# A change to a kernel

A Trainium2 kernel in raw Bass. Each change is traced through the code before it is run; then its result is given, and at the end why.

## The inputs

From the reference program:

~~~python
kernel_name = 'mk_audio_tower_d2_tok_audfeat512_r4_128af0'
~~~

The reference program's inputs, by name, type and shape:

~~~text
x: float32 [64, 125, 128]
L0_tok_Wl: float32 [124, 128]
L0_tok_bl: float32 [124]
L0_tok_bias: float32 [128]
L0_tok_Wc: float32 [512, 128, 31]
L0_tok_bc: float32 [512]
L0_tok_W2: float32 [128, 512]
L0_tok_b2: float32 [128]
L0_attn_wq: complex64 [8, 16, 16]
L0_attn_wk: complex64 [8, 16, 16]
L0_attn_wv: complex64 [8, 16, 16]
L0_attn_w1: complex64 [128, 128]
L0_attn_w2: complex64 [128, 128]
L0_attn_gn_scale: float32 [128]
L0_attn_gn_bias: float32 [128]
L0_ffn_Wg: float32 [128, 8]
L0_ffn_W1: float32 [8, 128, 512]
L0_ffn_b1: float32 [8, 512]
L0_ffn_W2: float32 [8, 512, 128]
L0_ffn_b2: float32 [8, 128]
L1_attn_Wq: float32 [128, 512]
L1_attn_Wkv: float32 [128, 1024]
L1_attn_Wo: float32 [512, 128]
L1_attn_mu: float32 [2, 8, 64]
L1_attn_gamma: float32 [128]
L1_attn_beta: float32 [128]
L1_ffn_gate_w: float32 [128, 16]
L1_ffn_gate_b: float32 [16]
L1_ffn_shared_w1: float32 [128, 192]
L1_ffn_shared_b1: float32 [192]
L1_ffn_shared_w2: float32 [96, 128]
L1_ffn_shared_b2: float32 [128]
L1_ffn_shared_act: float32 [5]
L1_ffn_expert_w1: float32 [16, 128, 192]
L1_ffn_expert_b1: float32 [16, 192]
L1_ffn_expert_w2: float32 [16, 96, 128]
L1_ffn_expert_b2: float32 [16, 128]
L1_ffn_expert_act: float32 [16, 5]
~~~

## The kernel

This version passes the check below. Parts that the changes do not touch are left out, as marked.

~~~python
import math
from contextlib import ExitStack
import numpy as np
import concourse.bass as bass
from concourse import mybir
F32 = mybir.dt.float32
F32R = mybir.dt.float32r
U32 = mybir.dt.uint32
ALU = mybir.AluOpType
ACT = mybir.ActivationFunctionType
AX = mybir.AxisListType
NB, T, C = 64, 125, 128
# ... lines 13 to 16 left out
S = T - KT + 1
SP = S + 1
GB = 4
NG = NB // GB
N = GB * SP
# ... lines 22 to 27 left out
E1, FI = 16, 96
# ... lines 29 to 46 left out
    for first, end in zip(starts, ends):
# ... lines 48 to 51 left out
        def sb(name, shape, dt=F32):
            return ctx.enter_context(nc.sbuf_tensor("a_" + name, shape, dt))
        def pb(name):
            return ctx.enter_context(nc.psum_tensor("a_" + name, [128, 512], F32))
        def sem(name):
            signals.append(sems.enter_context(nc.semaphore("a_" + name)))
            return signals[-1]
# ... lines 59 to 68 left out
        EARLY, HELD = (6, 4, 4), 4
# ... lines 70 to 87 left out
        at = [0]
# ... lines 89 to 101 left out
        at[0] = 0
# ... lines 103 to 115 left out
        s_raw = [sem(f"raw_in{s}") for s in range(WS)]
# ... lines 117 to 126 left out
        s_cmm, s_zc, s_ez, s_rz, s_z, s_omm, s_h = (
            sem("z_time"), sem("z_copied"), sem("z_exp"), sem("z_relu"), sem("z"), sem("out_product"),
            sem("h"))
# ... lines 130 to 561 left out
    def __init__(self, nc, ctx, sems, signals, name, ident, eps, p_t, p_x, rows=SP, tiles=GB):
        def sb(n, shape):
            return ctx.enter_context(nc.sbuf_tensor(f"{name}_{n}", shape, F32))
        def sem(n):
            signals.append(sems.enter_context(nc.semaphore(f"{name}_{n}")))
            return signals[-1]
        self.nc, self.ident, self.eps, self.p_t, self.p_x, self.rows, self.tiles = nc, ident, eps, p_t, p_x, rows, tiles
# ... lines 569 to 576 left out
        self.s_hg, self.s_t1, self.s_stats, self.s_mv = sem("hg"), sem("to_rows"), sem("stats"), sem("mean_var")
        self.s_held = sem("dve_waits")
        self.s_var, self.s_rstd, self.s_xn, self.s_t2, self.s_xT = (
            sem("var_eps"), sem("rstd"), sem("xn"), sem("to_columns"), sem("xT"))
    def copy_in(self, dve, g, src, view=lambda ap: ap):
        dve.wait_ge(self.s_t1, g)
        self.nc.vector.tensor_copy(view(self.hg[:, :]), src).then_inc(self.s_hg, 1)
    def to_rows(self, pe, g):
        pe.wait_ge(self.s_hg, g + 1)
        pe.wait_ge(self.s_xn, g)
        for n in range(self.tiles):
            last = self.nc.tensor.transpose(self.p_t[0:self.rows, n * 128:(n + 1) * 128],
                                            self.hg[:, n * self.rows:(n + 1) * self.rows], self.ident[:, :])
        last.then_inc(self.s_t1, 1)
    def statistics(self, dve, g, rows=None):
# ... lines 592 to 604 left out
    def inverse_root(self, pool, g):
        pool.wait_ge(self.s_var, g + 1)
        self.nc.gpsimd.tensor_tensor(self.rstd[:, :], self.var[:, :], self.power[:, :], ALU.pow).then_inc(self.s_rstd, 1)
# ... lines 608 to 615 left out
    def to_columns(self, pe, g):
        pe.wait_ge(self.s_xn, g + 1)
        for n in range(self.tiles):
            last = self.nc.tensor.transpose(self.p_x[:, n * self.rows:(n + 1) * self.rows], self.xn[:, n, :],
                                            self.ident[0:self.rows, 0:self.rows])
        last.then_inc(self.s_t2, 1)
# ... lines 622 to 624 left out
def phase_retention_and_first_mixture(nc, own_sems, sems, used, w, hT, ident, slots):
    own, signals = [], []
    with ExitStack() as ctx:
        def sb(name, shape, dt=F32):
            return ctx.enter_context(nc.sbuf_tensor("b_" + name, shape, dt))
        def pb(name):
            return ctx.enter_context(nc.psum_tensor("b_" + name, [128, 512], F32))
        def sem(name):
            own.append(own_sems.enter_context(nc.semaphore("b_" + name)))
            return own[-1]
        def fb(name, shape, dt=F32):
            return ctx.enter_context(nc.sbuf_tensor("c_" + name, shape, dt))
        def fsem(name):
            signals.append(sems.enter_context(nc.semaphore("c_" + name)))
            return signals[-1]
        ROWS, FG = 128, NB * SP // WIDE
# ... lines 641 to 671 left out
        p_t, p_y = pb("p_t"), pb("p_y")
        p_p = [pb("p_p0"), pb("p_p1")]
# ... lines 674 to 682 left out
        s_t3, s_u, s_prod, s_om, s_h = sem("yn_columns"), sem("u"), sem("gated"), sem("out_product"), sem("h")
# ... lines 684 to 686 left out
        FQ = E0 * NF
# ... lines 688 to 693 left out
        b1 = fb("b1", [128, FQ])
# ... lines 695 to 706 left out
        shares = [fb(f"shares{i}", [128, 2, WIDE]) for i in range(2)]
        gelu_in = [pool_a[:, 1024 * i:1024 * (i + 1)].rearrange("p (a n) -> p a n", a=2) for i in range(SLOTS)]
        hid = [pool_b[:, 1024 * i:1024 * (i + 1)].rearrange("p (a n) -> p a n", a=2) for i in range(SLOTS)]
        both = [pool_c[:, WIDE * i:WIDE * (i + 1)] for i in range(SLOTS)]
# ... lines 711 to 717 left out
        s_kept, s_spread = fsem("shares_in_dram"), fsem("shares_spread")
        s_up, s_sc, s_ge, s_bo, s_down = fsem("up"), fsem("scaled"), fsem("gelu"), fsem("both"), fsem("down")
        s_mixed, s_set, s_b2, s_b2b = fsem("h"), fsem("set"), fsem("b2_sum"), fsem("b2_both")
# ... lines 721 to 762 left out
        CONST, FCONST = 16 * 7, 16 * 3
# ... lines 764 to 841 left out
            def route(g):
                pe.wait_ge(fln.s_xT, g + 1)
                for n in range(GB):
                    last = nc.tensor.matmul(p_t[0:ROWS, n * E0:(n + 1) * E0], fln.xT[:, n * ROWS:(n + 1) * ROWS], wg[:, :],
                                            start=True, stop=True, skip_group_check=True)
                last.then_inc(s_route, 1)
# ... lines 848 to 947 left out
        def _(act):
# ... lines 949 to 970 left out
            def copy_x(g, s):
                if exists(g - 2):
                    act.wait_ge(s_gate, g - 1)
                ln.copy_out(act, g, xT[s])
            def copy_in(g):
                act.wait_ge(ln.s_t1, g)
                nc.scalar.copy(ln.hg[:, :], h_flat[:, bass.ds(g * N, N)]).then_inc(ln.s_hg, 1)
            def normalise(g):
                act.wait_ge(s_nmr, g + 1)
                act.wait_ge(ln.s_t2, g)
                for n in range(GB):
                    last = nc.scalar.activation(ln.xn[:, n, :], p_t[0:SP, n * 128:(n + 1) * 128], ACT.Identity,
                                                bias=nmr[:, n:n + 1], scale=ln.rstd[:, n:n + 1])
# ... lines 984 to 1041 left out
            def mix(g, s, before, after):
                for q in range(FQ):
                    act.wait_ge(s_sc, FQ * g + q + 1 + SLOTS)
                    act.wait_ge(s_bo, FQ * g + q + 1)
                    nc.scalar.activation(hid[q % SLOTS][:, :, :], gelu_in[q % SLOTS][:, :, :], ACT.Gelu,
                                         bias=b1[:, q:q + 1]).then_inc(s_ge, 1)
# ... lines 1048 to 1056 left out
        def _(pool):
# ... lines 1058 to 1073 left out
            def exp_gap(g):
                pool.wait_ge(s_gap, g + 1)
                nc.gpsimd.tensor_tensor(odds[:, :], euler[:, :], gap[:, :], ALU.pow).then_inc(s_odds, 1)
# ... lines 1077 to 1119 left out
        def _(dve):
# ... lines 1121 to 1123 left out
            def negative_mean(g):
                dve.wait_ge(ln.s_rstd, g + 1)
                if exists(g - 1):
                    dve.wait_ge(ln.s_xn, g)
                v.scalar_tensor_tensor(nmr[:, :], ln.mv[:, :, 0], -1.0, ln.rstd[:, :], ALU.mult, ALU.mult)\
                    .then_inc(s_nmr, 1)
# ... lines 1130 to 1149 left out
            def masks(g, n):
# ... lines 1151 to 1250 left out
            def scale(g, q, s):
# ... lines 1252 to 1256 left out
            def store_h(g, s):
                dve.wait_ge(s_down, FQ * (g + 1) + SLOTS)
                at = h_flat[:, bass.ds(g * WIDE, WIDE)]
                v.scalar_tensor_tensor(at, p_o[s][:, 0:WIDE], b2_both[:, :], at, ALU.add, ALU.add).then_inc(s_mixed, 1)
# ... lines 1261 to 1298 left out
class Routing:
    N, ROWS, NG, PG, HALVES, RX = WIDE, 128, NB * SP // WIDE, WIDE // NB, 128 // NB, 4
    FAR = 3.0e38
    def __init__(self, nc, ctx, sems, signals, hT, ident, slots, s_sent):
        def sb(name, shape, dt=F32):
            return ctx.enter_context(nc.sbuf_tensor("r_" + name, shape, dt))
        def sem(name):
            signals.append(sems.enter_context(nc.semaphore("r_" + name)))
            return signals[-1]
        N, ROWS, NG, RX = self.N, self.ROWS, self.NG, self.RX
# ... lines 1309 to 1311 left out
        self.before = sb("before", [128, 128])
# ... lines 1313 to 1342 left out
        self.par = sb("par", [FI, 5, E1 + 1])
        self.b1 = sb("b1", [FI, 2, E1 + 1])
# ... lines 1345 to 1354 stand in the diff
            sem("to_columns"), sem("xT"), sem("gate_logits"), sem("logit"), sem("top"), sem("gap"), sem("want"), sem("less"))
        self.s_hots, self.s_hot, self.s_upto, self.s_ranks, self.s_carry, self.s_rank, self.s_mine = (
# ... lines 1357 to 1363 stand in the diff
            sp.dma_start(dst, src).then_inc(self.s_const, 16)
        for dst, src in ((self.par[:, :, :], w["epar"]), (self.b1[:, :, :], w["eb1"]), (self.sw1[:, :], w["eS1"]),
# ... lines 1366 to 1375 stand in the diff
        g.memset(self.euler[:, :], math.e).then_inc(self.s_set, 1)
        g.memset(self.ones[:, :], 1.0).then_inc(self.s_set, 1)
        g.memset(self.upto[:, 0, :], 0.0).then_inc(self.s_set, 1)
        for far in (*self.want1, *self.want2):
            g.memset(far[:, :, :], self.FAR).then_inc(self.s_set, 1)
    def tokens(self, p):
        return self.hT[:, :, p * self.PG:(p + 1) * self.PG].rearrange("p b (k n) -> p n k b", n=GB)
    def as_tokens(self, ap):
        return ap.rearrange("p (n k b) -> p n k b", n=GB, b=NB)
    def free(self, eng, p):
        if p >= self.RX:
            eng.wait_ge(self.s_sent[p % self.RX], 16 * 2 * GB * (p // self.RX))
    def copy_in(self, act, p):
        if p >= 2:
            act.wait_ge(self.s_t1, p - 1)
        self.nc.scalar.copy(self.as_tokens(self.hg[p % 2][:, :]), self.tokens(p)).then_inc(self.s_hg, 1)
    def rows(self, pe, p, bank):
        pe.wait_ge(self.s_hg, p + 1)
        for n in range(GB):
            last = self.nc.tensor.transpose(bank[0:self.ROWS, n * 128:(n + 1) * 128],
                                            self.hg[p % 2][:, n * self.ROWS:(n + 1) * self.ROWS], self.ident[:, :])
        last.then_inc(self.s_t1, 1)
    def keep_rows(self, act, p, bank):
        act.wait_ge(self.s_t1, p + 1)
        self.nc.scalar.copy(self.acc[:, p, :, :], bank[:, :].rearrange("p (n c) -> p n c", n=GB)).then_inc(self.s_kept, 1)
    def statistics(self, dve, p):
# ... lines 1402 to 1414 left out
    def inverse_root(self, pool, p):
        pool.wait_ge(self.s_var, p + 1)
        self.nc.gpsimd.tensor_tensor(self.rstd[:, :], self.var[:, :], self.power[:, :], ALU.pow).then_inc(self.s_rstd, 1)
    def normalise(self, eng, e, p):
# ... lines 1419 to 1425 left out
    def repeat_rows(self, eng, copy, p):
        x = self.rows_x[p % self.RX]
        eng.wait_ge(self.s_xn, p + 1)
        copy(x[:, 1, :, 0:128], x[:, 0, :, 0:128]).then_inc(self.s_dup, 1)
    def number_rows(self, eng, e, p):
        self.free(eng, p)
        e.tensor_copy(self.rows_x[p % self.RX][:, :, :, 129].bitcast(U32), self.ids[:, :, p * GB:(p + 1) * GB])\
            .then_inc(self.s_ids, 1)
    def columns(self, pe, p, bank):
        pe.wait_ge(self.s_xn, p + 1)
        for n in range(GB):
            last = self.nc.tensor.transpose(bank[:, n * self.ROWS:(n + 1) * self.ROWS], self.rows_x[p % self.RX][:, 0, n, 0:128],
                                            self.ident[0:self.ROWS, 0:self.ROWS])
        last.then_inc(self.s_t2, 1)
    def copy_x(self, act, p, bank):
        act.wait_ge(self.s_t2, p + 1)
        self.nc.scalar.copy(self.xT[p][:, :], bank[:, :]).then_inc(self.s_xT, 1)
    def route(self, pe, p, bank):
        pe.wait_ge(self.s_xT, p + 1)
        for n in range(GB):
            last = self.nc.tensor.matmul(bank[0:self.ROWS, n * E1:(n + 1) * E1], self.xT[p][:, n * self.ROWS:(n + 1) * self.ROWS],
                                         self.wg[:, :], start=True, stop=True, skip_group_check=True)
        last.then_inc(self.s_route, 1)
    def read_logits(self, dve, p, bank):
# ... lines 1450 to 1455 left out
    def choose(self, dve, p):
# ... lines 1457 to 1474 left out
    def masks(self, dve, p):
# ... lines 1476 to 1485 left out
    def hots_before(self, eng, e, p):
        eng.wait_ge(self.s_hots, p + 1)
        for n in range(1, GB):
            eng.wait_ge(self.s_upto, 4 * p + n)
            e.tensor_tensor(self.upto[:, n + 1, :], self.upto[:, n, :], self.hots[:, n, :], ALU.add)\
                .then_inc(self.s_upto, 1)
    def exp_gap(self, pool, p):
        pool.wait_ge(self.s_gap, p + 1)
        if p >= 1:
            pool.wait_ge(self.s_share, p)
        self.nc.gpsimd.tensor_tensor(self.odds[:, :], self.euler[:, :], self.gap[:, :], ALU.pow).then_inc(self.s_odds, 1)
    def prefix(self, pe, p, bank):
        pe.wait_ge(self.s_upto, 4 * p + 4)
        self.nc.tensor.matmul(bank[:, 0:E1], self.before[:, :], self.upto[:, GB, :], start=True, stop=True, skip_group_check=True)
        self.nc.tensor.matmul(bank[:, E1:2 * E1], self.ones[:, :], self.upto[:, GB, :], start=True, stop=True,
                              skip_group_check=True).then_inc(self.s_ranks, 1)
    def read_prefix(self, dve, p, bank):
# ... lines 1503 to 1510 left out
    def ranks(self, eng, e, p):
# ... lines 1512 to 1522 left out
    def places(self, dve, p):
# ... lines 1524 to 1530 left out
    def shares(self, dve, p):
# ... lines 1532 to 1539 left out
    def send(self, pool, p, which=range(2 * GB)):
# ... lines 1541 to 1545 left out
        for at in which:
# ... lines 1547 to 1550 left out
def phase_attention(nc, block, sems, used, w, hT, ident, r):
    signals = []
    with ExitStack() as ctx:
        def sb(name, shape, dt=F32):
            return ctx.enter_context(nc.sbuf_tensor("d_" + name, shape, dt))
        def pb(name, shape=(128, 512)):
            return ctx.enter_context(nc.psum_tensor("d_" + name, list(shape), F32))
        def sem(name):
            signals.append(sems.enter_context(nc.semaphore("d_" + name)))
            return signals[-1]
        PB = 4
        NSTEP = SP // PB
        M = PB * NB
        NT = PB // 2
        SCALE = AD ** -0.5
# ... lines 1566 to 1592 left out
        p_p = [pb("p_p0"), pb("p_p1")]
        p_t, p_w, p_pt, p_v = pb("p_t"), pb("p_w"), pb("p_pt"), pb("p_v")
        ln1 = Layernorm(nc, ctx, sems, signals, "d_ln1", ident, LN_EPS, p_t, p_t, rows=128, tiles=NT)
        ln2 = Layernorm(nc, ctx, sems, signals, "d_ln2", ident, LN_EPS, p_w, p_w, rows=128, tiles=NT)
        s_const, s_set, s_proj, s_q, s_k, s_v = (
            sem("const"), sem("set"), sem("projected"), sem("q"), sem("k"), sem("v"))
        s_qsq, s_ksq = sem("q_squares"), sem("k_squares")
        s_s, s_r0, s_dist, s_min, s_low, s_shift, s_exp, s_sum, s_inv, s_prob = (
            sem("scores"), sem("r0"), sem("dist"), sem("min"), sem("low"), sem("shifted"), sem("exp"),
            sem("sum"), sem("inv"), sem("prob"))
        s_held = sem("pe_waits")
        s_nmr = [sem("mean_rstd1"), sem("mean_rstd2")]
        s_pt, s_ptc, s_pv, s_vec, s_wo, s_res, s_y2, s_h = (
            sem("probT_made"), sem("probT"), sem("values"), sem("vec"), sem("out_product"), sem("x_kept"), sem("y2"),
            sem("h"))
        def columns(g):
            return hT[:, :, g * PB:(g + 1) * PB].rearrange("p n s -> p s n")
# ... lines 1610 to 1616 stand in the diff
            return slice(64 * a, 64 * a + 64)
        def exists(g):
            return 0 <= g < NSTEP
# ... lines 1620 to 1626 left out
        CONST = 16 * 8
        @block.tensor
        def _(pe):
# ... lines 1630 to 1669 left out
            def turn(g, t):
# ... lines 1671 to 1678 left out
            def apply(g, s, t):
# ... lines 1680 to 1704 left out
            def output(g):
# ... lines 1706 to 1715 left out
            def body(g, s):
# ... lines 1717 to 1754 left out
                if here:
                    if g >= 4:
                        pe.wait_ge(r.s_kept if g % 2 == 0 else r.s_xT, g // 2 - 1)
                    apply(g, s, 0)
                if last:
                    ln2.to_rows(pe, g - 1)
            ln1.to_rows(pe, 0)
            ln1.to_columns(pe, 0)
            pe.wait_ge(s_const, CONST)
            pe.wait_ge(r.s_const, r.CONST)
            pe.wait_ge(r.s_set, r.SET)
            for i in range(2 * NHP):
                project(0, i)
# ... lines 1768 to 1773 stand in the diff
                if hp == 0 and exists(g - 2):
                    act.wait_ge(s_s, NT * (g - 1))
                act.wait_ge(s_proj, 10 * g + 2 * hp + 1)
                nc.scalar.copy(qq[s][:, hp, :], p_p[0][:, 0:M]).then_inc(s_q, 1)
                act.wait_ge(s_q, NHP * g + hp + 1)
                nc.scalar.activation(q_sq[s][:, hp, :], qq[s][:, hp, :], ACT.Square).then_inc(s_qsq, 1)
            def key_squares(g, s, t):
                act.wait_ge(s_k, NHP * (g + 1))
                b = slice(2 * t, 2 * t + 2)
                for k in range(KINDS):
                    last = nc.scalar.activation(k_sq[s][:, b, :, k, :].rearrange("p b h j -> p (b h) j"),
                                                kk[s][:, b, :, k, :].rearrange("p b h j -> p (b h) j"), ACT.Square,
                                                scale=1.0 if k == 0 else 3.0 ** -0.5)
# ... lines 1787 to 1793 left out
            def copy_in(g):
                act.wait_ge(ln1.s_t1, g)
                nc.scalar.copy(by_position(ln1.hg[:, :]), columns(g)).then_inc(ln1.s_hg, 1)
            def normalise(ln, which, g):
                act.wait_ge(s_nmr[which], g + 1)
                act.wait_ge(ln.s_t2, g)
                for t in range(NT):
                    last = nc.scalar.activation(ln.xn[:, t, :], ln.p_t[:, t * 128:(t + 1) * 128], ACT.Identity,
                                                bias=nmr[which][:, t:t + 1], scale=ln.rstd[:, t:t + 1])
                last.then_inc(ln.s_xn, 1)
            def scale_y(g):
                act.wait_ge(ln2.s_t2, g + 1)
                if exists(g - 1):
                    act.wait_ge(s_h, g)
                nc.scalar.activation(y2[:, :], p_w[:, 0:M], ACT.Identity, bias=gb[:, 1:2], scale=gb[:, 0:1]).then_inc(s_y2, 1)
            def copy_x(g):
                if exists(g - 1):
                    act.wait_ge(s_proj, 10 * g)
                    act.wait_ge(s_res, g)
                ln1.copy_out(act, g)
            def relu(g, t):
                act.wait_ge(s_s, NT * g + t + 1)
                ps = p_s[:, :, :].rearrange("p b (h k j) -> p (b h) k j", h=NHP, k=KINDS)
                nc.scalar.activation(r0[t][:, :, :, :].rearrange("p b h j -> p (b h) j"), ps[:, :, 0, :], ACT.Relu,
                                     scale=-1.0).then_inc(s_r0, 1)
# ... lines 1819 to 1821 left out
            def probs_out(g, t):
                i = NT * g + t
                act.wait_ge(s_pt, i + 1)
                if t > 0 or exists(g - 1):
                    act.wait_ge(s_pv, i)
                nc.scalar.copy(probT[:, :, :], p_pt[:, :].rearrange("p (h i) -> p h i", h=NHP)).then_inc(s_ptc, 1)
            def vec_out(g, t):
# ... lines 1829 to 1835 left out
            def body(g, s):
# ... lines 1837 to 1868 left out
                if here:
                    probs_out(g, 0)
# ... lines 1871 to 1873 left out
                if here:
                    vec_out(g, 0)
# ... lines 1876 to 1881 stand in the diff
                    normalise(ln1, 0, g + 2)
            copy_in(0)
            normalise(ln1, 0, 0)
            copy_in(1)
            copy_x(0)
            for hp in range(NHP):
                queries(0, 0, hp)
            for t in range(NT):
                key_squares(0, 0, t)
# ... lines 1891 to 1896 stand in the diff
            nc.gpsimd.memset(ln2.power[:, :], -0.5).then_inc(s_set, 1)
            r.fill(pool)
            clear_runs(pool, used)
            pool.wait_ge(s_set, 2)
            ln1.inverse_root(pool, 0)
            ln1.inverse_root(pool, 1)
            def routing(g):
# ... lines 1904 to 1907 left out
                else:
# ... lines 1909 to 1917 left out
                    if p >= 1:
                        r.ranks(pool, nc.gpsimd, p - 1)
            pool.wait_ge(r.s_set, r.SET)
            pool.wait_ge(r.s_const, r.CONST)
            def body(g, s):
                if g >= 4:
                    routing(g)
                if exists(g + 2):
                    ln1.inverse_root(pool, g + 2)
# ... lines 1927 to 1932 stand in the diff
            wide = [128, 2 * NHP, 64]
# ... lines 1934 to 1972 left out
            def residual(g, s):
                dve.wait_ge(s_wo, g + 1)
                dve.wait_ge(s_res, g + 1)
                if exists(g - 1):
                    dve.wait_ge(ln2.s_t1, g)
                v.tensor_tensor(ln2.hg[:, :], p_w[:, 0:M], x_res[s][:, :], ALU.add).then_inc(ln2.s_hg, 1)
# ... lines 1979 to 1983 left out
            def store_h(g):
                dve.wait_ge(s_y2, g + 1)
                at = columns(g)
                v.tensor_tensor(at, by_position(y2[:, :]), at, ALU.add).then_inc(s_h, 1)
            def negative_mean(ln, which, g):
                dve.wait_ge(ln.s_rstd, g + 1)
                if exists(g - 1):
                    dve.wait_ge(ln.s_xn, g)
                v.scalar_tensor_tensor(nmr[which][:, :], ln.mv[:, :, 0], -1.0, ln.rstd[:, :], ALU.mult, ALU.mult)\
                    .then_inc(s_nmr[which], 1)
# ... lines 1994 to 2005 left out
            def body(g, s):
# ... lines 2007 to 2033 left out
                if last:
                    residual(g - 1, 1 - s)
                if exists(g + 2):
                    ln1.statistics(dve, g + 2)
# ... lines 2038 to 2041 left out
                if exists(g + 2):
# ... lines 2043 to 2048 stand in the diff
            dve.wait_ge(r.s_const, r.CONST)
            dve.wait_ge(r.s_set, r.SET)
            v.tensor_copy(r.carry[:, :], r.first[:, :]).then_inc(r.s_carry, 1)
            keep(0, 0)
            for hp in range(NHP):
                keys(0, 0, hp)
# ... lines 2055 to 2060 stand in the diff
    PG = WIDE // NB
    HALVES = ROWS // NB
    signals = []
    with ExitStack() as ctx:
        def sb(name, shape, dt=F32):
            return ctx.enter_context(nc.sbuf_tensor("e_" + name, shape, dt))
        def pb(name):
            return ctx.enter_context(nc.psum_tensor("e_" + name, [128, 512], F32))
# ... lines 2069 to 2093 stand in the diff
        passed = sb("passed", [MAXB, E1])
        held = sb("held", [MAXB, E1])
# ... lines 2096 to 2099 left out
        wb = [sb(f"wb{i}", [128, WROW]) for i in range(RL)]
# ... lines 2101 to 2105 left out
        bact = [sb(f"bact{i}", [HIDR, BLK]) for i in range(RA)]
        by = [sb(f"by{i}", [128, 128]) for i in range(RY)]
        RF, AT = 4, 4
        yb = [sb(f"yb{i}", [ROWS, GB, 2, 128]) for i in range(RF)]
# ... lines 2110 to 2117 stand in the diff
        s_tab, s_more = sem("table"), sem("table_part")
        s_load = [sem(f"block_in{i}") for i in range(RL)]
# ... lines 2120 to 2122 left out
        s_yb = [sem(f"y_in{i}") for i in range(RF)]
        s_sum, s_fin, s_out = sem("first_sum"), sem("finished"), sem("stored")
# ... lines 2125 to 2132 stand in the diff
                first = g * PG + k * GB
                many = min(GB, S - first)
                eng.dma_start(out[:, first:first + many, :], acc[k * NB:(k + 1) * NB, g, 0:many, :]).then_inc(s_out, 16)
        @block.sync
# ... lines 2137 to 2148 stand in the diff
            why = "the counts of all tokens bound the number of blocks"
            def load_rows(k, at):
# ... lines 2151 to 2188 left out
        def _(pe):
# ... lines 2190 to 2218 left out
            def turn(k):
                i = k % RL
                pe.wait_ge(s_load[i], 32 * (k // RL + 1))
                if k >= 2:
                    pe.wait_ge(s_bx, k - 1)
                nc.tensor.transpose(q_x[k % 2][:, 0:BLK], xb[i][:, 0:128], ident[:, :]).then_inc(s_bt, 1)
# ... lines 2225 to 2232 left out
            def down(k):
                i = k % RL
                pe.wait_ge(s_ba, k + 1)
                if k >= 2:
                    pe.wait_ge(s_by, k - 1)
# ... lines 2238 to 2254 stand in the diff
            for g in range(1, EARLY):
                if g + 1 < EARLY:
# ... lines 2257 to 2260 left out
            pe.wait_ge(s_tab, TABLE)
            pe.wait_ge(r.s_carry, 2 * NG + 1)
            pe.wait_ge(s_sclipu, EARLY)
# ... lines 2264 to 2279 left out
        def _(act):
            def shared_silu(g):
# ... lines 2282 to 2284 left out
                nc.scalar.activation(sswish[:, :], sgate[:, :], ACT.Silu, bias=prm[:, SLOPEB, E1:E1 + 1],
                                     scale=prm[:, SLOPE, E1:E1 + 1]).then_inc(s_ssw, 1)
            def keep(g):
                act.wait_ge(s_sdown, g + 1)
                nc.scalar.copy(acc[:, g, :, :], p_a[:, :].rearrange("p (n c) -> p n c", n=GB)).then_inc(s_acc, 1)
            def block_x(k):
# ... lines 2291 to 2293 left out
                nc.scalar.copy(xbT[k % RB][:, :], q_x[k % 2][:, 0:BLK]).then_inc(s_bx, 1)
            def block_silu(k):
                i = k % RL
                act.wait_ge(s_bg, k + 1)
                if k >= RB:
                    act.wait_ge(s_ba, k - RB + 1)
# ... lines 2300 to 2313 stand in the diff
                shared_silu(g)
                if g > 0:
                    keep(g - 1)
            keep(EARLY - 1)
# ... lines 2318 to 2339 left out
        def _(pool):
            def send_back(k):
                pool.wait_ge(s_by, k + 1)
                nc.gpsimd.indirect_dma_start(
# ... lines 2344 to 2356 stand in the diff
        @block.vector
        def _(dve):
            v = nc.vector
            def clip_gate(g, bank):
# ... lines 2361 to 2363 left out
                v.tensor_scalar(sgate[:, :], bank[0:FI, 0:N], prm[:, HIG, E1:E1 + 1], prm[:, LOG, E1:E1 + 1], ALU.min, ALU.max)\
# ... lines 2365 to 2371 left out
            def shared_clip(g):
                clip_gate(g, p_g)
                clip_lift(g, p_u)
            def shared_act(g):
                dve.wait_ge(s_ssw, g + 1)
                dve.wait_ge(s_sclipu, g + 1)
                if g >= 1:
# ... lines 2379 to 2432 stand in the diff
            r.ranks(dve, v, NG - 1)
            r.places(dve, NG - 1)
            r.shares(dve, NG - 1)
            shared_clip(1)
            dve.wait_ge(r.s_carry, 2 * NG + 1)
            v.tensor_tensor(count[:, :], carry[:, :], first[:, :], ALU.subtract).then_inc(s_tab, 1)
# ... lines 2439 to 2441 left out
            v.tensor_tensor(more[:, :, :], count[0:MAXB, :].unsqueeze(2).to_broadcast([MAXB, E1, PERE]),
                            number[:, 1:1 + PERE].unsqueeze(1).to_broadcast([MAXB, E1, PERE]), ALU.is_gt).then_inc(s_tab, 1)
            dve.wait_ge(s_tab, 2)
            v.tensor_reduce(need[0][:, E1:2 * E1], more[:, :, :], AX.X, ALU.add).then_inc(s_tab, 1)
            for i, d in enumerate((1, 2, 4, 8)):
                dve.wait_ge(s_tab, 3 + i)
                src, dst = need[i % 2], need[1 - i % 2]
                v.tensor_tensor(dst[:, E1:2 * E1], src[:, E1:2 * E1], src[:, E1 - d:2 * E1 - d], ALU.add).then_inc(s_tab, 1)
            dve.wait_ge(s_tab, 7)
            ends = need[0][:, E1:2 * E1]
            v.tensor_scalar(passed[:, :], ends, number[:, 0:1], None, ALU.is_le).then_inc(s_more, 1)
            dve.wait_ge(s_more, 1)
            v.tensor_reduce(which[:, :], passed[:, :], AX.X, ALU.add)
            v.tensor_tensor(held[:, :], passed[:, :], ends, ALU.mult).then_inc(s_more, 1)
            dve.wait_ge(s_more, 2)
            v.tensor_reduce(starts[:, :], held[:, :], AX.X, ALU.max)
            v.scalar_tensor_tensor(place[:, 1:2], which[:, :], float(PERE), number[:, 0:1], ALU.mult, ALU.add)
            v.tensor_scalar(place[:, 0:1], which[:, :], float(E1 - 1), None, ALU.min).then_inc(s_more, 1)
            dve.wait_ge(s_more, 3)
            v.tensor_tensor(place[:, 1:2], place[:, 1:2], starts[:, :], ALU.subtract).then_inc(s_more, 1)
# ... lines 2462 to 2467 stand in the diff
            def block_clip(k):
                i, bank = k % RL, q_gu[k % 2]
                def limit(j):
                    return wb[i][0:FI, PR + j:PR + j + 1]
# ... lines 2472 to 2474 left out
                v.tensor_scalar(bgate[k % RB][:, :], bank[0:FI, 0:BLK], limit(HIG), limit(LOG), ALU.min, ALU.max).then_inc(s_bg, 1)
                v.tensor_scalar(bup[k % RB][:, :], bank[0:FI, BLK:2 * BLK], limit(HIU), limit(LOU), ALU.min, ALU.max).then_inc(s_bu, 1)
# ... lines 2477 to 2504 left out
def layouts(x):
# ... lines 2506 to 2559 left out
    d["aWo"] = f(np.asarray(x["L1_attn_Wo"]).reshape(NHP, 128, C).transpose(1, 0, 2))
    d["amu"] = f(np.asarray(x["L1_attn_mu"]).reshape(2, NHP, 128).transpose(2, 0, 1))
    d["agb"] = f(np.stack([x["L1_attn_gamma"], x["L1_attn_beta"]], 1))
    head = np.arange(128) // 64
    d["neg_half"] = np.where(head[:, None] == head[None, :], -0.5, 0.0).astype(np.float32)
    d["q_rows"] = f(np.broadcast_to(np.repeat([-0.5, -1.5], 64).astype(np.float32), (128, 128)))
    stacked = {n: np.concatenate([x["L1_ffn_expert_" + n], np.asarray(x["L1_ffn_shared_" + n])[None]])
# ... lines 2567 to 2574 stand in the diff
    d["eb1"] = f(stacked["b1"].reshape(E1 + 1, FI, 2).transpose(1, 2, 0))
    d["ebefore"] = np.triu(np.ones((128, 128), np.float32), 1)
    place = np.arange(2 * NB * SP).reshape(NB * SP // WIDE, 128, GB, 2)
    d["eids"] = f(place.astype(np.uint32).transpose(1, 3, 0, 2).reshape(128, 2, -1))
    d["efirst"] = f(np.broadcast_to(np.arange(E1, dtype=np.float32) * NB * SP, (128, E1)))
    steps = np.broadcast_to(float(BLK) * np.arange(PERE), (MAXB, PERE))
    d["enumber"] = f(np.concatenate([np.arange(MAXB)[:, None], steps], 1).astype(np.float32))
    d["mask"] = f(np.tile(np.where((pos >= 0) & (pos < T), 0.0, MASKED).astype(np.float32), (1, HK)))
    return d
def build(nc, w, out):
    with ExitStack() as ctx:
        hT = ctx.enter_context(nc.sbuf_tensor("hT", [C, NB, SP], F32))
        ident = ctx.enter_context(nc.sbuf_tensor("identity", [128, 128], F32))
# ... lines 2588 to 2615 left out
~~~

## The check

Each version is built for the chip and then run in the instruction-level simulator with its race detector on. The run must end, and the outputs must be finite and agree with the reference within bounds. A version can fail by a data race, a semaphore race, a deadlock, NaN or inf, wrong values, a read of memory that it has not written, or a refusal by the build. The simulator fills memory that was never written with NaN and refuses most reads of bytes that still belong to an earlier tile. The race detector takes semaphore waits and drains, with what follows from them, as order. Queue order serves between TensorE's matmuls and transposes, except in the row-tile case below; on another engine it does not order a compute instruction's write after an earlier compute instruction's read, whatever the distance. It also counts as data races, when nothing orders them, two engines on one PSUM bank and 32-partition quadrant, reads included; two matmuls from different row tiles of one tiling mode into one bank and quadrant; and two Pool instructions in which different Q7 cores both read or both write the same 16 partitions, the cores being counted from each operand's start partition. A wait on an engine's compute instruction covers its earlier compute instructions. Most reads of SBUF or PSUM bytes last written under another tensor's name are refused, padding included.

## Change 1, to the kernel above

~~~diff
--- before.py
+++ after.py
@@ -1345,10 +1345,18 @@
         self.sw1 = sb("sw1", [128, 2 * FI])
         self.sw2 = sb("sw2", [FI + 1, 128])
         self.number = sb("number", [MAXB, 1 + PERE])
+        self.prm = sb("prm", [FI, 8, E1 + 1])
+        self.tiny = sb("tiny", [FI, E1 + 1])
+        self.inv = sb("inv", [FI, E1 + 1])
+        self.raw_abs = sb("raw_abs", [FI, 2, E1 + 1])
+        self.raw_exp = sb("raw_exp", [FI, 2, E1 + 1])
+        self.raw_pos = sb("raw_pos", [FI, 2, E1 + 1])
+        self.clamp = sb("clamp", [FI, 2, E1 + 1])
+        self.sact = sb("sact", [FI + 1, N])
         self.pos = [sb(f"pos{i}", [ROWS, 2 * GB], U32) for i in range(RX)]
         self.s_const, self.s_set, self.s_hg, self.s_t1, self.s_kept = (
             sem("const"), sem("set"), sem("hg"), sem("to_rows"), sem("rows_kept"))
-        self.s_par = sem("parameters_in")
+        self.s_par, self.s_raw, self.s_prm = sem("parameters_in"), sem("clamps_raw"), sem("parameters_made")
         self.s_stats, self.s_mv, self.s_var, self.s_rstd, self.s_xn, self.s_dup, self.s_ids = (
             sem("stats"), sem("mean_var"), sem("var_eps"), sem("rstd"), sem("xn"), sem("xn_again"), sem("row_numbers"))
         self.s_t2, self.s_xT, self.s_route, self.s_logit, self.s_top, self.s_gap, self.s_want, self.s_less = (
@@ -1357,7 +1365,9 @@
             sem("hots"), sem("hot"), sem("hots_upto"), sem("ranks"), sem("carry"), sem("rank"), sem("mine"))
         self.s_posf, self.s_pos, self.s_odds, self.s_total, self.s_first, self.s_share = (
             sem("posf"), sem("pos"), sem("odds"), sem("total"), sem("first_share"), sem("share"))
-    CONST, SET, PARAMETERS = 16 * 5, 8, 16 * 5
+    CONST, SET, PARAMETERS, MADE = 16 * 5, 8, 16 * 5, 7
+    SMALLEST = 2.0 ** -40
+    HIG, LOG, HIU, LOU, SLOPE, SLOPEB, LIFT, SCALE = range(8)
     def load(self, sp, w):
         for dst, src in ((self.wg[:, :], w["eWg"]), (self.gate_b[:, :], w["egb"].partition_broadcast(self.ROWS)),
                          (self.before[:, :], w["ebefore"]), (self.ids[:, :, :], w["eids"]), (self.first[:, :], w["efirst"])):
@@ -1366,10 +1376,42 @@
                          (self.sw2[:, :], w["eS2"]), (self.number[:, :], w["enumber"])):
             sp.dma_start(dst, src).then_inc(self.s_par, 16)
     def attention_over(self, eng):
-        eng.wait_ge(self.s_ranks, self.NG - 2)
-        eng.wait_ge(self.s_hg, self.NG)
-        eng.wait_ge(self.s_carry, 2 * (self.NG - 2) + 1)
-        eng.wait_ge(self.s_mine, self.NG - 2)
+        eng.wait_ge(self.s_t1, self.NG)
+        eng.wait_ge(self.s_kept, self.NG)
+        eng.wait_ge(self.s_logit, self.NG - 1)
+        eng.wait_ge(self.s_rstd, self.NG - 1)
+    def raw_clamps(self, act):
+        a = self.nc.scalar
+        act.wait_ge(self.s_par, self.PARAMETERS)
+        a.activation(self.raw_abs[:, :, :], self.par[:, 3:5, :], ACT.Abs).then_inc(self.s_raw, 1)
+        act.wait_ge(self.s_raw, 1)
+        a.activation(self.raw_exp[:, :, :], self.raw_abs[:, :, :], ACT.Exp, scale=-1.0).then_inc(self.s_raw, 1)
+        act.wait_ge(self.s_raw, 2)
+        a.activation(self.raw_abs[:, :, :], self.raw_exp[:, :, :], ACT.Ln, bias=1.0).then_inc(self.s_raw, 1)
+    def make_parameters(self, dve):
+        v, par, b1, prm, tiny, s_prm = self.nc.vector, self.par, self.b1, self.prm, self.tiny, self.s_prm
+        v.memset(self.sact[FI:FI + 1, :], 1.0)
+        dve.wait_ge(self.s_par, self.PARAMETERS)
+        v.tensor_scalar(self.raw_pos[:, :, :], par[:, 3:5, :], 0.0, None, ALU.max)
+        v.scalar_tensor_tensor(tiny[:, :], par[:, 0, :], -1.0, par[:, 0, :], ALU.mult, ALU.max).then_inc(s_prm, 1)
+        v.tensor_tensor(prm[:, self.LIFT, :], b1[:, 1, :], par[:, 2, :], ALU.add)
+        dve.wait_ge(s_prm, 1)
+        v.tensor_scalar(tiny[:, :], tiny[:, :], self.SMALLEST, self.SMALLEST, ALU.is_lt, ALU.mult).then_inc(s_prm, 1)
+        dve.wait_ge(s_prm, 2)
+        v.tensor_tensor(prm[:, self.SLOPE, :], par[:, 0, :], tiny[:, :], ALU.add).then_inc(s_prm, 1)
+        dve.wait_ge(s_prm, 3)
+        v.reciprocal(self.inv[:, :], prm[:, self.SLOPE, :]).then_inc(s_prm, 1)
+        v.tensor_tensor(prm[:, self.SLOPEB, :], prm[:, self.SLOPE, :], b1[:, 0, :], ALU.mult)
+        dve.wait_ge(s_prm, 4)
+        v.tensor_tensor(prm[:, self.SCALE, :], par[:, 1, :], self.inv[:, :], ALU.mult)
+        dve.wait_ge(self.s_raw, 3)
+        v.tensor_tensor(self.clamp[:, :, :], self.raw_pos[:, :, :], self.raw_abs[:, :, :], ALU.add).then_inc(s_prm, 1)
+        dve.wait_ge(s_prm, 5)
+        v.tensor_tensor(prm[:, self.HIG:self.LOU:2, :], self.clamp[:, :, :], b1[:, :, :], ALU.subtract)
+        v.scalar_tensor_tensor(prm[:, self.LOG:self.SLOPE:2, :], self.clamp[:, :, :], -1.0, b1[:, :, :], ALU.mult, ALU.subtract)\
+            .then_inc(s_prm, 1)
+        dve.wait_ge(s_prm, 6)
+        v.tensor_scalar(self.sw2[0:FI, :], self.sw2[0:FI, :], prm[:, self.SCALE, E1:E1 + 1], None, ALU.mult).then_inc(s_prm, 1)
     def fill(self, pool):
         g = self.nc.gpsimd
         g.memset(self.power[:, :], -0.5).then_inc(self.s_set, 1)
@@ -1610,7 +1652,7 @@
         def by_position(ap):
             return ap.rearrange("p (s n) -> p s n", s=PB)
         def steps(eng, body):
-            for g in range(NSTEP + 2):
+            for g in range(NSTEP):
                 body(g, g % 2)
         QUARTERS = [(b, a) for b in range(2) for a in range(2)]
         def half(a):
@@ -1768,6 +1810,20 @@
             values(0)
             norm_rows(1)
             steps(pe, body)
+            end, s = NSTEP - 1, (NSTEP - 1) % 2
+            turn(end, 1)
+            r.rows(pe, r.NG - 2, p_t)
+            r.route(pe, r.NG - 3, p_p[0])
+            apply(end, s, 1)
+            ln2.to_columns(pe, end - 1)
+            output(end)
+            ln2.to_rows(pe, end)
+            r.prefix(pe, r.NG - 3, p_p[1])
+            ln2.to_columns(pe, end)
+            r.columns(pe, r.NG - 2, p_t)
+            pe.wait_ge(r.s_logit, r.NG - 2)
+            r.route(pe, r.NG - 2, p_p[0])
+            r.rows(pe, r.NG - 1, p_t)
         @block.scalar
         def _(act):
             def queries(g, s, hp):
@@ -1876,6 +1932,8 @@
                 if g >= 3 and g % 2 == 1:
                     act.wait_ge(s_h, g - 1)
                     r.copy_in(act, g // 2 - 1)
+                if g == 1:
+                    r.raw_clamps(act)
                 if ahead:
                     key_squares(g + 1, 1 - s, 1)
                 if exists(g + 2):
@@ -1891,6 +1949,19 @@
             values_out(0, 0)
             normalise(ln1, 0, 1)
             steps(act, body)
+            end = NSTEP - 1
+            probs_out(end, 1)
+            normalise(ln2, 1, end - 1)
+            r.keep_rows(act, r.NG - 2, p_t)
+            vec_out(end, 1)
+            scale_y(end - 1)
+            normalise(ln2, 1, end)
+            scale_y(end)
+            r.copy_x(act, r.NG - 2, p_t)
+            act.wait_ge(s_h, NSTEP)
+            r.copy_in(act, r.NG - 1)
+            r.repeat_rows(act, nc.scalar.copy, r.NG - 2)
+            r.keep_rows(act, r.NG - 1, p_t)
         @block.gpsimd
         def _(pool):
             nc.gpsimd.memset(ln1.power[:, :], -0.5).then_inc(s_set, 1)
@@ -1927,6 +1998,13 @@
                 if exists(g - 1):
                     ln2.inverse_root(pool, g - 1)
             steps(pool, body)
+            r.send(pool, r.NG - 4, range(0, 3))
+            r.exp_gap(pool, r.NG - 3)
+            r.send(pool, r.NG - 4, range(3, 5))
+            ln2.inverse_root(pool, NSTEP - 1)
+            r.send(pool, r.NG - 4, range(5, 6))
+            r.inverse_root(pool, r.NG - 2)
+            r.send(pool, r.NG - 4, range(6, 2 * GB))
         @block.vector
         def _(dve):
             v = nc.vector
@@ -2043,6 +2121,8 @@
                     negative_mean(ln1, 0, g + 2)
                 if last:
                     ln2.statistics(dve, g - 1)
+                if g == 1:
+                    r.make_parameters(dve)
             ln1.statistics(dve, 0)
             negative_mean(ln1, 0, 0)
             dve.wait_ge(s_const, CONST)
@@ -2055,6 +2135,27 @@
             ln1.statistics(dve, 1)
             negative_mean(ln1, 0, 1)
             steps(dve, body)
+            end = NSTEP - 1
+            r.places(dve, r.NG - 4)
+            r.shares(dve, r.NG - 4)
+            negative_mean(ln2, 1, end - 1)
+            r.read_logits(dve, r.NG - 3, p_p[0])
+            r.choose(dve, r.NG - 3)
+            store_h(end - 1)
+            residual(end, end % 2)
+            r.masks(dve, r.NG - 3)
+            r.hots_before(dve, v, r.NG - 3)
+            ln2.statistics(dve, end)
+            r.statistics(dve, r.NG - 2)
+            negative_mean(ln2, 1, end)
+            r.read_prefix(dve, r.NG - 3, p_p[1])
+            r.ranks(dve, v, r.NG - 3)
+            r.normalise(dve, v, r.NG - 2)
+            r.number_rows(dve, v, r.NG - 2)
+            store_h(end)
+            r.places(dve, r.NG - 3)
+            r.shares(dve, r.NG - 3)
+            r.read_logits(dve, r.NG - 2, p_p[0])
     return signals
 def phase_second_mixture(nc, block, sems, w, ident, out, slots, s_sent, s_back, r):
     N, ROWS, NG = WIDE, 128, NB * SP // WIDE
@@ -2069,25 +2170,16 @@
         def sem(name):
             signals.append(sems.enter_context(nc.semaphore("e_" + name)))
             return signals[-1]
-        SMALLEST = 2.0 ** -40
         UP, DN, PR, WROW = FI, 2 * FI, 2 * FI + 128, 2 * FI + 128 + 8
-        HIG, LOG, HIU, LOU, SLOPE, SLOPEB, LIFT, SCALE = range(8)
+        HIG, LOG, HIU, LOU, SLOPE, SLOPEB, LIFT, SCALE = r.HIG, r.LOG, r.HIU, r.LOU, r.SLOPE, r.SLOPEB, r.LIFT, r.SCALE
         RL, RA, RB, RY, RX = 16, 4, 3, len(s_back), r.RX
         acc, xT, first, carry = r.acc, r.xT, r.first, r.carry
-        par, b1, sw1, sw2, number = r.par, r.b1, r.sw1, r.sw2, r.number
+        prm, sact, sw1, sw2, number = r.prm, r.sact, r.sw1, r.sw2, r.number
         HIDR = FI + 1
         blob = sb("blob", [128, E1, WROW])
-        prm = sb("prm", [FI, 8, E1 + 1])
-        tiny = sb("tiny", [FI, E1 + 1])
-        inv = sb("inv", [FI, E1 + 1])
-        raw_abs = sb("raw_abs", [FI, 2, E1 + 1])
-        raw_exp = sb("raw_exp", [FI, 2, E1 + 1])
-        raw_pos = sb("raw_pos", [FI, 2, E1 + 1])
-        clamp = sb("clamp", [FI, 2, E1 + 1])
         sgate = sb("sgate", [FI, N])
         sup = sb("sup", [FI, N])
         sswish = sb("sswish", [FI, N])
-        sact = sb("sact", [HIDR, N])
         count = sb("count", [ROWS, E1])
         more = sb("more", [MAXB, E1, PERE])
         need = [sb(f"need{i}", [MAXB, 2 * E1]) for i in range(2)]
@@ -2110,8 +2202,7 @@
         p_t, p_x, p_l, p_r = pb("p_t"), pb("p_x"), pb("p_l"), pb("p_r")
         p_g, p_u, p_a, p_s = pb("p_g"), pb("p_u"), pb("p_a"), pb("p_s")
         q_x, q_gu, q_y = [p_t, p_x], [p_g, p_u], [p_l, p_r]
-        s_w, s_b2in, s_set, s_par, s_prm, s_prep, s_blob = (
-            sem("weights_in"), sem("b2_in"), sem("set"), sem("par"), sem("prm"), sem("prepared"), sem("blob_out"))
+        s_w, s_prep, s_blob = sem("weights_in"), sem("prepared"), sem("blob_out")
         s_sup, s_sclip, s_sclipu, s_ssw, s_sact, s_sdown, s_acc = (
             sem("shared_up"), sem("shared_gate"), sem("shared_lift"), sem("shared_swish"), sem("shared_act"),
             sem("shared_down"), sem("acc"))
@@ -2125,8 +2216,8 @@
         again = nc.dram_tensor("e_again", (2 * NB * SP, 128), F32, kind="Internal").ap()
         weights = nc.dram_tensor("e_weights", (E1, 128, WROW), F32, kind="Internal").ap()
         blocks = slots.rearrange("(b p) c -> b p c", p=BLK)
-        TABLE, SET = 9, 2 + RA
-        EARLY, PACE = 7, 18
+        TABLE = 9
+        EARLY, PACE = 6, 18
         def store(eng, g):
             eng.wait_ge(s_fin, g + 1)
             for k in range(HALVES):
@@ -2137,12 +2228,9 @@
         def _(sp):
             r.attention_over(sp)
             sp.dma_start(blob[:, :, 0:DN], w["eW1"]).then_inc(s_w, 16)
-            sp.dma_start(blob[0:FI, :, DN:PR], w["eW2"]).then_inc(s_w, 16)
-            sp.wait_ge(s_set, SET)
-            sp.dma_start(blob[FI:HIDR, :, DN:PR], w["eb2"]).then_inc(s_b2in, 16)
+            sp.dma_start(blob[:, :, DN:WROW], w["eW2"]).then_inc(s_w, 16)
             sp.wait_ge(s_w, 32)
-            sp.wait_ge(s_b2in, 16)
-            sp.wait_ge(s_prep, 2)
+            sp.wait_ge(s_prep, 1)
             sp.dma_start(weights.rearrange("e p c -> p e c"), blob[:, :, :]).then_inc(s_blob, 16)
             sp.wait_ge(s_blob, 16)
             sp.wait_ge(s_tab, TABLE)
@@ -2238,17 +2326,12 @@
                 nc.tensor.matmul(q_y[k % 2][:, 0:128], bact[k % RA][:, :], wb[i][0:HIDR, DN:PR], start=True, stop=True,
                                  skip_group_check=True).then_inc(s_bd, 1)
             r.attention_over(pe)
-            r.rows(pe, NG - 1, p_t)
-            r.route(pe, NG - 2, p_l)
-            pe.wait_ge(r.s_par, r.PARAMETERS)
             shared_up(0)
+            r.prefix(pe, NG - 2, p_r)
             r.columns(pe, NG - 1, p_x)
-            pe.wait_ge(r.s_logit, NG - 1)
             r.route(pe, NG - 1, p_l)
-            r.prefix(pe, NG - 2, p_r)
             shared_up(1)
-            pe.wait_ge(s_set, SET)
-            pe.wait_ge(s_prep, 1)
+            pe.wait_ge(r.s_prm, r.MADE)
             shared_down(0)
             pe.wait_ge(r.s_carry, 2 * (NG - 1) + 1)
             r.prefix(pe, NG - 1, p_r)
@@ -2300,14 +2383,7 @@
                 nc.scalar.activation(bswish[k % RB][:, :], bgate[k % RB][:, :], ACT.Silu,
                                      bias=wb[i][0:FI, PR + SLOPEB:PR + SLOPEB + 1], scale=wb[i][0:FI, PR + SLOPE:PR + SLOPE + 1])\
                     .then_inc(s_bs, 1)
-            r.keep_rows(act, NG - 1, p_t)
             r.attention_over(act)
-            act.wait_ge(r.s_par, r.PARAMETERS)
-            nc.scalar.activation(raw_abs[:, :, :], par[:, 3:5, :], ACT.Abs).then_inc(s_par, 1)
-            act.wait_ge(s_par, 1)
-            nc.scalar.activation(raw_exp[:, :, :], raw_abs[:, :, :], ACT.Exp, scale=-1.0).then_inc(s_par, 1)
-            act.wait_ge(s_par, 2)
-            nc.scalar.activation(raw_abs[:, :, :], raw_exp[:, :, :], ACT.Ln, bias=1.0).then_inc(s_par, 1)
             r.copy_x(act, NG - 1, p_x)
             r.repeat_rows(act, nc.scalar.copy, NG - 1)
             for g in range(EARLY):
@@ -2344,13 +2420,13 @@
                     out=again, out_offset=bass.IndirectOffsetOnAxis(ap=xb[k % RL][:, 129:130].bitcast(U32), axis=0),
                     in_=by[k % RY][:, :], in_offset=None, bounds_check=2 * NB * SP - 1, oob_is_err=False)\
                     .then_inc(s_back[k % RY], 16)
-            r.send(pool, NG - 3, range(0, 3))
+            r.send(pool, NG - 3, range(0, GB))
             r.inverse_root(pool, NG - 1)
             r.exp_gap(pool, NG - 2)
-            r.send(pool, NG - 3, range(3, 2 * GB))
-            r.send(pool, NG - 2, range(0, GB))
+            r.send(pool, NG - 3, range(GB, 2 * GB))
+            r.send(pool, NG - 2, range(0, 6))
             r.exp_gap(pool, NG - 1)
-            r.send(pool, NG - 2, range(GB, 2 * GB))
+            r.send(pool, NG - 2, range(6, 2 * GB))
             r.send(pool, NG - 1)
             for k in range(MAXB):
                 send_back(k)
@@ -2379,54 +2455,25 @@
                     dve.wait_ge(s_sdown, g)
                 v.scalar_tensor_tensor(sact[0:FI, :], sup[:, :], prm[:, LIFT, E1:E1 + 1], sswish[:, :], ALU.add, ALU.mult)\
                     .then_inc(s_sact, 1)
-            r.places(dve, NG - 3)
-            r.shares(dve, NG - 3)
+            r.choose(dve, NG - 2)
             r.statistics(dve, NG - 1)
-            r.read_logits(dve, NG - 2, p_l)
-            r.choose(dve, NG - 2)
             r.masks(dve, NG - 2)
             r.hots_before(dve, v, NG - 2)
             r.normalise(dve, v, NG - 1)
             r.number_rows(dve, v, NG - 1)
             r.attention_over(dve)
-            v.memset(blob[FI:128, :, DN:WROW], 0.0).then_inc(s_set, 1)
-            v.memset(sact[FI:HIDR, :], 1.0).then_inc(s_set, 1)
-            for a in bact:
-                v.memset(a[FI:HIDR, :], 1.0).then_inc(s_set, 1)
-            dve.wait_ge(r.s_par, r.PARAMETERS)
-            dve.wait_ge(s_set, SET)
-            v.tensor_scalar(raw_pos[:, :, :], par[:, 3:5, :], 0.0, None, ALU.max)
-            v.scalar_tensor_tensor(tiny[:, :], par[:, 0, :], -1.0, par[:, 0, :], ALU.mult, ALU.max).then_inc(s_prm, 1)
-            v.tensor_tensor(prm[:, LIFT, :], b1[:, 1, :], par[:, 2, :], ALU.add)
-            dve.wait_ge(s_prm, 1)
-            v.tensor_scalar(tiny[:, :], tiny[:, :], SMALLEST, SMALLEST, ALU.is_lt, ALU.mult).then_inc(s_prm, 1)
-            dve.wait_ge(s_prm, 2)
-            v.tensor_tensor(prm[:, SLOPE, :], par[:, 0, :], tiny[:, :], ALU.add).then_inc(s_prm, 1)
-            dve.wait_ge(s_prm, 3)
-            v.reciprocal(inv[:, :], prm[:, SLOPE, :]).then_inc(s_prm, 1)
-            v.tensor_tensor(prm[:, SLOPEB, :], prm[:, SLOPE, :], b1[:, 0, :], ALU.mult)
-            dve.wait_ge(s_prm, 4)
-            v.tensor_tensor(prm[:, SCALE, :], par[:, 1, :], inv[:, :], ALU.mult)
-            dve.wait_ge(s_par, 3)
-            v.tensor_tensor(clamp[:, :, :], raw_pos[:, :, :], raw_abs[:, :, :], ALU.add).then_inc(s_prm, 1)
-            dve.wait_ge(s_prm, 5)
-            v.tensor_tensor(prm[:, HIG:LOU:2, :], clamp[:, :, :], b1[:, :, :], ALU.subtract)
-            v.scalar_tensor_tensor(prm[:, LOG:SLOPE:2, :], clamp[:, :, :], -1.0, b1[:, :, :], ALU.mult, ALU.subtract)\
-                .then_inc(s_prm, 1)
-            dve.wait_ge(s_prm, 6)
-            v.tensor_copy(blob[0:FI, :, PR:WROW].rearrange("p e j -> p j e"), prm[:, :, 0:E1])
-            v.tensor_scalar(sw2[0:FI, :], sw2[0:FI, :], prm[:, SCALE, E1:E1 + 1], None, ALU.mult).then_inc(s_prep, 1)
-            shared_clip(0)
             r.read_prefix(dve, NG - 2, p_r)
             r.ranks(dve, v, NG - 2)
             r.places(dve, NG - 2)
             r.shares(dve, NG - 2)
+            shared_clip(0)
             r.read_logits(dve, NG - 1, p_l)
             r.choose(dve, NG - 1)
             r.masks(dve, NG - 1)
             r.hots_before(dve, v, NG - 1)
             shared_act(0)
             dve.wait_ge(s_w, 32)
+            v.tensor_copy(blob[0:FI, :, PR:WROW].rearrange("p e j -> p j e"), prm[:, :, 0:E1])
             v.tensor_tensor(blob[0:FI, :, DN:PR], blob[0:FI, :, DN:PR],
                             prm[:, SCALE, 0:E1].unsqueeze(2).to_broadcast([FI, E1, 128]), ALU.mult).then_inc(s_prep, 1)
             r.read_prefix(dve, NG - 1, p_r)
@@ -2462,6 +2509,8 @@
             shared_act(1)
             dve.wait_ge(s_more, 5)
             v.tensor_copy(table[:, 0:MAXB], p_l[0:2, 0:MAXB]).then_inc(s_tab, 2)
+            for a in bact:
+                v.memset(a[FI:HIDR, :], 1.0)
             for g in range(2, EARLY):
                 shared_clip(g)
                 shared_act(g)
@@ -2567,8 +2616,10 @@
                for n in ("b1", "act")}
     d["eWg"], d["egb"] = f(x["L1_ffn_gate_w"]), f(x["L1_ffn_gate_b"])
     d["eW1"] = f(np.asarray(x["L1_ffn_expert_w1"]).reshape(E1, C, FI, 2).transpose(1, 0, 3, 2).reshape(C, E1, 2 * FI))
-    d["eW2"] = f(np.asarray(x["L1_ffn_expert_w2"]).transpose(1, 0, 2))
-    d["eb2"] = f(np.asarray(x["L1_ffn_expert_b2"])[None])
+    second = np.zeros((128, E1, 128 + 8), np.float32)
+    second[0:FI, :, 0:128] = np.asarray(x["L1_ffn_expert_w2"]).transpose(1, 0, 2)
+    second[FI, :, 0:128] = np.asarray(x["L1_ffn_expert_b2"])
+    d["eW2"] = second
     d["eS1"] = f(np.asarray(x["L1_ffn_shared_w1"]).reshape(C, FI, 2).transpose(0, 2, 1).reshape(C, 2 * FI))
     d["eS2"] = f(np.concatenate([x["L1_ffn_shared_w2"], np.asarray(x["L1_ffn_shared_b2"])[None]]))
     d["epar"] = f(np.broadcast_to(stacked["act"].T[None], (FI, 5, E1 + 1)))
~~~

### Trace

1. The hunks, in order.
- Routing init: `prm`, `tiny`, `inv`, `raw_abs`, `raw_exp`, `raw_pos`, `clamp`, `sact` become `r_` SBUF tensors; new `s_raw`, `s_prm`.
- Constants `MADE = 7`, `SMALLEST`, `HIG..SCALE`.
- `attention_over` waits on `s_t1`, `s_kept`, `s_logit`, `s_rstd`; new `raw_clamps` (ACT), `make_parameters` (DVE).
- `steps` runs `NSTEP` trips instead of `NSTEP + 2`.
- Hand-written tails on PE, ACT, Pool, DVE; banks `p_t`, `p_w`, `p_p[0]`, `p_p[1]`, `p_pt`, `p_v`.
- `raw_clamps` and `make_parameters` called at `g == 1`.
- Second mixture: local buffers, `s_b2in`, `s_set`, `s_par`, `s_prm`, `SET` removed; `EARLY` 7 to 6.
- SP: `eW2` fills `blob[:, :, DN:WROW]`; waits `s_prep` 1.
- PE, ACT, Pool, DVE openings reordered; the copy into `blob` moved; `bact` memsets moved, without increments.
- Host: `eW2` becomes [128, 16, 136], `eb2` folded in.

2. `make_parameters`. `s_prm` increments: `tiny` 1, `tiny` 2, SLOPE 3, `inv` 4, `clamp` 5, LOG 6, `sw2` 7, equal to `MADE`. `raw_pos` carries no increment, but the wait for 1 is on a later DVE instruction and covers it. SCALE is read after the wait for 6, which covers it too. `raw_abs`: Abs writes, Exp reads after `s_raw` 1, Ln overwrites after 2, DVE reads after 3. `HIG:LOU:2` is 0 and 2, `LOG:SLOPE:2` is 1 and 3, matching [96, 2, 17]. The memset starts at partition 96, a quadrant start. PE reads `sw2` and row 96 of `sact` after `pe.wait_ge(r.s_prm, r.MADE)`, which closes both.

3. Loop tail. `tokens` takes groups of `PG = WIDE // NB` positions; the tail treats one routing group as two attention steps, so NSTEP = 2·NG. Let E = NSTEP − 1. PE's `r.rows(NG-2)` needs `s_hg >= NG-1`; ACT's body at g = E calls `copy_in(E // 2 - 1)` = NG−2. Met. `rows(NG-1)` needs `s_hg >= NG`, given by ACT's tail after `s_h >= NSTEP`, which DVE's `store_h(end)` gives.

4. A cycle in the tails? PE `to_columns(end-1)` needs ACT `normalise(end-1)`, which needs DVE `negative_mean(end-1)`, third in DVE's tail. DVE `store_h(end-1)` needs `scale_y(end-1)`, after `vec_out(end, 1)`, after PE `apply(end, s, 1)`. `residual(end)` needs `output(end)`. `ln2.statistics(end)` needs `to_rows(end)`, then Pool's `inverse_root`, `negative_mean(end)`, ACT `normalise`, PE `to_columns(end)`. PE's `prefix(NG-3)` before it needs `hots_before(NG-3)`, ahead on DVE. `columns(NG-2)` needs `r.normalise(NG-2)`, which follows `read_prefix`. The printed waits form a chain, no loop.

5. Bank `p_t` in the tail. `rows(NG-2)` writes; ACT `keep_rows(NG-2)` reads after `s_t1 >= NG-1`. Is `columns(NG-2)`, the next write, ordered after that read? PE's `to_columns(end)` waits `ln2.s_xn >= end+1`, incremented by ACT's `normalise(ln2, 1, end)`, later than `keep_rows` on ACT, so covered. Next ACT `copy_x(NG-2)` reads `p_t`; PE's `route(NG-2)` waits `s_xT >= NG-1` before `rows(NG-1)` overwrites it. `keep_rows(NG-1)` waits `s_t1 >= NG`. Closed.

6. Banks `p_p`. `route(NG-2)` overwrites `p_p[0]` after the new `pe.wait_ge(r.s_logit, r.NG - 2)`, the read of group NG−3. `prefix(NG-3)` writes `p_p[1]`; the waits that order it after that bank's earlier readers are left out. Bank `p_w`: `output(end)` follows `to_columns(end-1)`, which `scale_y(end-1)` reads; the waits of `output` are left out.

7. The phase boundary. The `d_` tensors are freed and `e_` tensors take their bytes. `s_t1 >= NG` is PE's last attention instruction, `s_kept >= NG` ACT's last, `s_logit >= NG-1` DVE's last `read_logits(NG-2)`, `s_rstd >= NG-1` Pool's `r.inverse_root(NG-2)`, later than its last `ln2.inverse_root`. All four engines are covered; the removed waits are implied. DVE's work before its `attention_over` names only `r` methods without a bank argument.

8. `blob`. Widths: DN = 192, PR = 320, WROW = 328; `WROW - DN` = 136 equals the host's `128 + 8`, over all 128 partitions, so the removed memset is replaced by host zeros and row 96 holds `b2`. The DMA now writes columns 320..327, which DVE's copy overwrites; the copy sits after `dve.wait_ge(s_w, 32)`, the full count of both DMAs. `s_prep` has one increment now, on the multiply after the copy, and SP waits for 1. Copy and multiply touch disjoint columns.

9. Reads of `prm` in the second mixture. DVE's `shared_clip(0)` and the copy follow DVE's own wait for `s_prm` 6, which covers all rows. ACT's `shared_silu` follows `attention_over(act)`, whose `s_logit` wait covers earlier DVE instructions. `shared_up(0)` lost its `s_par` wait; DVE waited on `s_par` at g = 1 and PE waits on DVE's later `s_logit`, so `sw1` has landed.

10. Second-mixture banks. The removed `pe.wait_ge(r.s_logit, NG - 1)` now lives in `attention_over`. `prefix(NG-2, p_r)` waits `s_upto >= 4(NG-2)+4`; DVE's `hots_before(NG-2)` precedes its `attention_over`. `prefix(NG-1)` waits `s_carry >= 2NG-1`, after `read_prefix(NG-2)`. `shared_clip(0)` reads `p_g`, `p_u`; its waits and those of `shared_up(1)` are left out. `normalise(NG-1)` needs Pool's `inverse_root(NG-1)`, behind `send(NG-3, 0..3)`, whose `places` and `shares` were made in the attention tail. No stall results.

11. `bact` ones rows. The memsets write partition 96 with no increment. PE's `down(k)` reads `bact[k % RA][:, :]` after `s_ba >= k+1`. Who increments `s_ba`? ACT's `block_silu` waits on it to reuse `bswish`, so the reader of `bswish` increments it; the lines are left out, and the matching `shared_act` is a DVE instruction. DVE's block work is defined after the memsets' position in its stream, and a wait on a later DVE instruction covers them. The memsets follow `attention_over(dve)`, so the reused bytes are free.

12. `EARLY` = 6 enters as a name in `range(1, EARLY)`, `s_sclipu >= EARLY`, `keep(EARLY - 1)` and `range(2, EARLY)`; the loops for later groups are left out. Space: the moved tensors now live during attention: `sact` 4·N bytes, `prm` 544, `tiny` and `inv` 68 each, four of 136. That is about 3.3 KiB for N = 512; the total cannot be formed.

13. Same-engine neighbours in DVE's tail. `hots_before(dve, v, ...)` waits `s_hots` and `s_upto` before each read. `store_h(end)` reads and writes `hT` columns; ACT's `copy_in(NG-1)` reads them after `s_h >= NSTEP`. `scale_y(end)` rewrites `y2` after `s_h >= end`. `residual(end)` rewrites `ln2.hg` after `ln2.s_t1 >= end`.

14. Weighing. No fault follows from the printed lines. The riskiest new accesses are the `p_t` reuse in the tail, closed by the `ln2.s_xn` wait in `to_columns(end)` and the `s_xT` wait in `route`, and the unsignalled `bact` memsets, closed by `pe.wait_ge(s_ba, k + 1)`. Remaining exposure lies in omitted method bodies under the new order and in SBUF space. The forecast is a pass, with a data race the likeliest alternative.

Verdict before the run: it passes the check (chance of passing: 57 in 100).

### Result

The version passed the check. It also gave the right result on a Trainium2 chip.

## Why change 1 passed

A near version failed with a data race:

~~~text
RaceCondition: Serialization hazard (Pool instruction with Q7 core 6 writing SBUF partitions 96-111 then Pool instruction with Q7 core 0 writing SBUF partitions 96-111): the earlier instruction is Pool instruction #472 and engine Pool is only synchronized with Pool instructions through #466 when the current instruction issues; two Q7 cores both reading, or both writing, the same 16 SBUF partitions at the same time can corrupt data and hang the Pool engine (seen on trn2 hardware). Make the Pool engine wait for the earlier instruction's completion before it issues the current one.
Earlier instruction:
[cut]
~~~

From that version to this one:

~~~diff
--- before.py
+++ after.py
@@ -1366,5 +1366,5 @@
         self.s_posf, self.s_pos, self.s_odds, self.s_total, self.s_first, self.s_share = (
             sem("posf"), sem("pos"), sem("odds"), sem("total"), sem("first_share"), sem("share"))
-    CONST, SET, PARAMETERS, MADE = 16 * 5, 9, 16 * 5, 7
+    CONST, SET, PARAMETERS, MADE = 16 * 5, 8, 16 * 5, 7
     SMALLEST = 2.0 ** -40
     HIG, LOG, HIU, LOU, SLOPE, SLOPEB, LIFT, SCALE = range(8)
@@ -1391,4 +1391,5 @@
     def make_parameters(self, dve):
         v, par, b1, prm, tiny, s_prm = self.nc.vector, self.par, self.b1, self.prm, self.tiny, self.s_prm
+        v.memset(self.sact[FI:FI + 1, :], 1.0)
         dve.wait_ge(self.s_par, self.PARAMETERS)
         v.tensor_scalar(self.raw_pos[:, :, :], par[:, 3:5, :], 0.0, None, ALU.max)
@@ -1418,5 +1419,4 @@
         g.memset(self.ones[:, :], 1.0).then_inc(self.s_set, 1)
         g.memset(self.upto[:, 0, :], 0.0).then_inc(self.s_set, 1)
-        g.memset(self.sact[FI:FI + 1, :], 1.0).then_inc(self.s_set, 1)
         for far in (*self.want1, *self.want2):
             g.memset(far[:, :, :], self.FAR).then_inc(self.s_set, 1)
~~~

The most exposed line is the one that sets the ones row of `sact`. With `FI` = 96, `self.sact[FI:FI + 1, :]` is partition 96 alone.

The near version put that memset in Pool's `fill`, between `g.memset(self.upto[:, 0, :], 0.0)` and the memsets of `want1` and `want2`, with no wait among them. The deciding rule is in the message: two Q7 cores must not write the same 16 partitions unordered, and the check counts cores from each operand's start partition. A memset starting at partition 0 gives 96-111 to core 6 (6 × 16 = 96); one starting at 96 gives them to core 0. The message does not name the two memsets, but core 0 on 96-111 means an instruction that starts at partition 96, and the `sact` memset is the only instruction that the repair takes off Pool. In the passing `fill` the printed memsets all start at partition 0, so each core keeps its own partitions.

The Trainium skill, "GPSIMD Engine Reference", agrees that consecutive Pool instructions are no barrier between cores. On trn2 this has been seen to corrupt data and hang the engine, as the message says; the near version was not run on a chip.

This version has `v.memset(self.sact[FI:FI + 1, :], 1.0)` on VectorE, first in `make_parameters`, and `SET` at 8. It carries no increment; `pe.wait_ge(r.s_prm, r.MADE)` before `shared_down(0)` waits on the seventh `s_prm` increment, a later VectorE instruction, which covers it.

The trace in hindsight. Step 2 decided it: the `sact` memset sits on VectorE at partition 96, and `pe.wait_ge(r.s_prm, r.MADE)` covers it; the seven increments recount to `MADE` = 7. One sum is off: the sizes in step 12 add up to 3,272 bytes, about 3.2 KiB and not 3.3 KiB, which does not change the verdict. The trace did not note that Pool would have failed for this memset.

Resting on left-out lines or a guess: step 3 (NSTEP = 2·NG, inferred), step 6 (the earlier readers of `p_p[1]`, the waits of `output`), step 10 (`shared_clip`, `shared_up`), step 11 (VectorE as the incrementer of `s_ba`), step 12 (N = 512, the total).

The result settles these: the moved tensors fit, the tails end, and the detector found no race on `p_w`, `p_p` or the unsignalled `bact` rows. No second fault was named.

To carry over. When a memset of a partial partition range, such as one row at partition 96, is moved to another engine, check whether it lands on Pool next to instructions that start at another partition with no wait between them. On VectorE, check that a wait on the memset's own increment or on that of a later VectorE compute instruction stands before the first reader.
